# A change to a kernel

A Trainium2 kernel in raw Bass. Each change is traced through the code before it is run; then its result is given, and at the end why.

## The inputs

From the reference program:

~~~python
kernel_name = 'mk_seq_postln_d1_jaxref_r4_b46bf4'
~~~

The reference program's inputs, by name, type and shape:

~~~text
L0_attn_x: float32 [2, 2048, 256]
L0_attn_w_qkv: float32 [768, 256]
L0_attn_w_o: float32 [256, 256]
L0_attn_ln1_g: float32 [256]
L0_attn_ln1_b: float32 [256]
L0_attn_ln2_g: float32 [256]
L0_attn_ln2_b: float32 [256]
L0_attn_mlp_w1: float32 [1024, 256]
L0_attn_mlp_b1: float32 [1024]
L0_attn_mlp_w2: float32 [256, 1024]
L0_attn_mlp_b2: float32 [256]
L0_ffn_wqkv: float32 [2, 256, 1536]
L0_ffn_q_scale: float32 [2, 64]
L0_ffn_k_scale: float32 [2, 64]
L0_ffn_wo: float32 [2, 512, 256]
L0_ffn_ln_g: float32 [2, 256]
L0_ffn_ln_b: float32 [2, 256]
L0_ffn_w1: float32 [2, 256, 1364]
L0_ffn_b1: float32 [2, 1364]
L0_ffn_w2: float32 [2, 682, 256]
L0_ffn_b2: float32 [2, 256]
~~~

## The kernel

This version passes the check below. Parts that the changes do not touch are left out, as marked.

~~~python
from contextlib import ExitStack
import concourse.bass as bass
import numpy as np
from concourse import mybir
F32 = mybir.dt.float32
F32R = mybir.dt.float32r
ALU = mybir.AluOpType
ACT = mybir.ActivationFunctionType
AX = mybir.AxisListType
P = 128
B, SEQ, D = 2, 2048, 256
TOK = B * SEQ
NCH = TOK // P
U = 4
ITERS = NCH // U
KD = D // P
GT = 4 * P
NGRP = TOK // GT
LAYERS = 2
# ... lines 20 to 25 left out
        self.NH, self.DH = heads, dim
# ... lines 27 to 34 left out
        self.WCOLS = KD * self.QKV + self.KO * D
# ... lines 36 to 40 left out
ATT_A = Attention(heads=16, dim=16, rows=48, row_step=64, ahead=1)
ATT_B = Attention(heads=8, dim=64, rows=64, row_step=64, ahead=2)
class Mlp:
    def __init__(self, hidden, tile, gated):
        self.H, self.FT, self.gated = hidden, tile, gated
# ... lines 46 to 48 left out
        self.WCOLS = KD * self.IN + self.NF * D
MLP_A = Mlp(4 * D, P, False)
MLP_B = Mlp(int(D * 4 * 2 / 3), 114, True)
WA = max(ATT_A.WCOLS, ATT_B.WCOLS)
WM = max(MLP_A.WCOLS, MLP_B.WCOLS)
def build(nc, io):
    x_state = nc.dram_tensor("x_state", ((LAYERS + 1) * TOK, D), F32, kind="Internal").ap()
# ... lines 56 to 59 left out
    with ctx:
        def sbuf(name, shape, dt=F32, at=ctx):
            return at.enter_context(nc.sbuf_tensor(name, shape, dt))
        def sem(name):
            return ctx.enter_context(nc.semaphore(name))
        bank = [ctx.enter_context(nc.psum_tensor(f"bank{i}", [P, 512], F32)) for i in range(8)]
        work = bank[0:3]
# ... lines 67 to 71 left out
        wm_hi, wm_lo = sbuf("wm_hi", [P, WM], F32R), sbuf("wm_lo", [P, WM], F32R)
        ident = sbuf("ident", [P, P])
        zero_row = sbuf("zero_row", [P, 2, P])
        minus_half = sbuf("minus_half", [P, 16])
# ... lines 76 to 81 stand in the diff
        v_tok = [sbuf(f"v_tok{i}", [P, 512], at=at_ctx) for i in range(U)]
        masked = [sbuf(f"masked{i}", [P, 512], at=at_ctx) for i in range(2)]
        probs = [sbuf(f"probs{i}", [P, 512], at=at_ctx) for i in range(2)]
        pt = [sbuf(f"pt{i}", [P, 512], at=at_ctx) for i in range(2)]
        neg_max = sbuf("neg_max", [P, 16], at=at_ctx)
        row_sum = sbuf("row_sum", [P, 2, 16], at=at_ctx)
# ... lines 88 to 94 stand in the diff
        b_ctx = ExitStack()
        rope_in = sbuf("rope_in", [P, U, D], at=b_ctx)
        rope = sbuf("rope", [P, 4, 64], at=b_ctx)
        rope_scale = sbuf("rope_scale", [P, 4, 64], at=b_ctx)
        qk = [sbuf("q_tok", [P, 512], at=b_ctx), sbuf("k_tok", [P, 512], at=b_ctx)]
# ... lines 100 to 111 left out
        stats = sbuf("stats", [P, 6], at=a_ctx)
        mean_var = sbuf("mean_var", [P, 2], at=a_ctx)
        var_eps = sbuf("var_eps", [P, 1], at=a_ctx)
        rstd = sbuf("rstd", [P, 1], at=a_ctx)
        q_stack = sbuf("q_stack", [P, 16, 4, 16], F32R, a_ctx)
        k_stack = sbuf("k_stack", [P, 16, 4, 16], F32R, a_ctx)
        q_t_a = sbuf("q_t_a", [P, ATT_A.NT, P], F32R, a_ctx)
        k_t_a = sbuf("k_t_a", [P, ATT_A.NT, (U + 1) * P], F32R, a_ctx)
# ... lines 120 to 138 stand in the diff
        g_sum = [sbuf(f"g_sum{i}", [P, 4, D], at=m_ctx) for i in range(2)]
        g_new = sbuf("g_new", [P, 4, D], at=m_ctx)
        g_fin = sbuf("g_fin", [P, 4, D], at=m_ctx)
        m_ctx.close()
        consts_loaded = sem("consts_loaded")
# ... lines 144 to 146 left out
        wa_loaded, wm_loaded = sem("wa_loaded"), sem("wm_loaded")
        wa_split, wm_split = sem("wa_split"), sem("wm_split")
        wa_hi_done, wm_hi_done = sem("wa_hi_done"), sem("wm_hi_done")
        def sems(prefix, names):
# ... lines 151 to 169 stand in the diff
                if not isinstance(v, int):
                    eng.lower_val(v)
# ... lines 172 to 195 left out
        def sp_attention(sp, c, S, layer):
            gated = c is ATT_B
            def load(n_local, slot):
                rows = bass.ds(n_local * P, P) if not isinstance(n_local, int) else slice(n_local * P, n_local * P + P)
                if c is ATT_A:
                    sp.dma_start(x_in[:, slot, 0:2, :].rearrange("p a d -> p (a d)"),
                                 io["x"][rows, :]).then_inc(S[f"load{slot}"], 16)
                    return
                srow = bass.ds(layer * TOK + n_local * P, P)
                hrow = bass.ds(layer * (TOK + P) + n_local * P, P)
                s = S[f"load{slot}"]
                sp.dma_start(x_in[:, slot, 0:3:2, :], x_state[srow, :].rearrange("p (a d) -> p a d", a=2)).then_inc(s, 16)
                sp.dma_start(x_in[:, slot, 1, :], x_state_sh[hrow, :]).then_inc(s, 16)
                sp.dma_start(rope_in[:, slot, :], io["rope"][rows, :]).then_inc(s, 16)
            def prologue(base):
# ... lines 211 to 219 left out
                else:
                    sp.dma_start(mask[:], io["mask_b"]).then_inc(S["params"], 16)
                    sp.dma_start(mask0[:], io["mask_b"]).then_inc(S["params"], 16)
                    sp.dma_start(mask0_prev[:], io["mask_b0"]).then_inc(S["params"], 16)
                    sp.dma_start(rope_scale[:].rearrange("p a d -> p (a d)"),
                                 io["rope_scale"][bass.ds(layer * P, P), :]).then_inc(S["params"], 16)
# ... lines 226 to 232 left out
            def step(g, e, j, g_local, more):
                sp.wait_ge(S["y_ready"], g + 1)
                rows = bass.ds(g_local * P, P) if not isinstance(g_local, int) else slice(g_local * P, g_local * P + P)
                hrows = bass.ds(g_local * P + 1, P) if not isinstance(g_local, int) else \
                    slice(g_local * P + 1, g_local * P + 1 + P)
                sp.dma_start(x_mid[rows, :], y_out[:, e % 2, :]).then_inc(S[f"store{e % 2}"], 16)
                if gated:
# ... lines 240 to 245 stand in the diff
                sp.wait_ge(S[f"store{e}"], n * (NCH // 2) + n if layer is None else
# ... lines 247 to 275 stand in the diff
                                   1 if layer is None else layer + 2)
            base = 0 if layer is None else layer * NGRP
            def store(t_local, t):
                s = S["store"]
                if c is MLP_A:
                    sp.wait_ge(S["fin_ready"], t + 1)
                    sp.dma_start(token_rows(x_state, t_local * GT), g_fin[:]).then_inc(s, 16)
                    sp.dma_start(token_rows(x_state_sh, t_local * GT + 1, slice(0, P)), g_fin[:, :, P:D]).then_inc(s, 16)
                    return
                sp.dma_start(token_rows(x_state, (layer + 1) * TOK + t_local * GT), g_new[:]).then_inc(s, 16)
                sp.dma_start(token_rows(x_state_sh, (layer + 1) * (TOK + P) + t_local * GT + 1, slice(0, P)),
                             g_new[:, :, P:D]).then_inc(s, 16)
                sp.wait_ge(S["fin_ready"], t + 1)
                sp.dma_start(token_rows(io["out"], t_local * GT), g_fin[:]).then_inc(S["out_store"], 16)
            n = 32
            with sp.Fori(0, NGRP // 2 - 1) as i:
                t0 = sp.snap(i * 2) if layer is None else sp.snap(layer * NGRP + i * 2)
# ... lines 293 to 298 stand in the diff
                store(NGRP - 2 + e, base + NGRP - 2 + e)
            sp.wait_ge(S["store"], base * n + (n * NGRP + n))
            if c is MLP_B:
                sp.wait_ge(S["out_store"], base * 16 + (16 * NGRP + 16))
            at = SEQ if c is MLP_A else (layer + 1) * (TOK + P) + SEQ
            r = slice(at, at + 1) if isinstance(at, int) else bass.ds(at, 1)
            sp.dma_start(x_state_sh[r, :], zero_row[0:1, 1, :]).then_inc(zero_rows_stored, 16)
        @block.sync
        def _(sp):
            for e in range(2):
                sp.sem_inc(SA[f"store{e}"], 16)
                sp.sem_inc(SB[f"store{e}"], 32)
            sp.sem_inc(MA["store"], 32)
            sp.sem_inc(MB["store"], 32)
# ... lines 313 to 323 stand in the diff
                sp_attention(sp, ATT_B, SB, layer)
                sp_mlp(sp, MLP_B, MB, layer)
# ... lines 326 to 330 left out
        def pe_attention(pe, c, S, layer):
# ... lines 332 to 336 left out
            def project(n, part, n_before=None):
                if part == 0:
                    pe.wait_ge(S["h_hi"], n + 1)
                    pe.wait_ge(S["h_lo"], n + 1)
                if c is ATT_A:
# ... lines 342 to 344 left out
                    done = S[["q_proj", "v_proj"][part]]
                else:
# ... lines 347 to 349 left out
                    done = S[["q_proj", "k_proj", "v_proj"][part]]
# ... lines 351 to 353 left out
                mm.then_inc(done, 1)
            def transpose_x(m, slot):
                if c is ATT_A:
                    pe.wait_ge(S["z_ready"], m + 1)
                    src = z[:, :]
                else:
                    pe.wait_ge(S[f"load{slot}"], load_count(c, m, slot))
                    src = x_in[:, slot, 0:2, :].rearrange("p a d -> p (a d)")
                for k in range(KD):
                    mm = nc.tensor.transpose(work[1][:, k * P:k * P + P], src[:, k * P:k * P + P], ident[:])
                mm.then_inc(S["xt_ready"], 1)
            def transpose_tiles(bank_, source, tile0, done):
                for i in range(4):
                    mm = nc.tensor.transpose(bank_[:, i * P:i * P + P], source[:, (tile0 + i) * P:(tile0 + i + 1) * P],
                                             ident[:])
# ... lines 369 to 376 stand in the diff
                    pe.wait_ge(S["kt_copied"], n * 2 + (part - 1))
                src = (k_stack if part < 2 else q_stack)[:].rearrange("p h s d -> p (h s d)").bitcast(F32)
                transpose_tiles(work[1 + part % 2], src, 4 * (part % 2), S["kt_ready" if part < 2 else "qt_ready"])
            def transpose_qk(n, projected):
                for i, (rotated, squared, done) in enumerate((("q_rot", "q_squared", "qt_ready"),
                                                              ("k_rot", "k_squared", "kt_ready"))):
                    if projected is not None:
                        pe.wait_ge(S[squared], projected + 1)
# ... lines 385 to 406 left out
            def value_pair(g, e, p):
                by, k, per = evacuator(c, p)
# ... lines 409 to 449 left out
            def step_a(g, e, j, g_local, more):
                for p in range(c.NP):
# ... lines 452 to 461 left out
                    if p == 0:
                        pe.wait_ge(S["v_copied"], g + 1)
# ... lines 464 to 473 left out
                    if p == 6 and more[2]:
                        transpose_x(g + 2, (e + 2) % U)
# ... lines 476 to 481 stand in the diff
                for p in range(c.NP):
# ... lines 483 to 487 left out
                    if p == 0:
                        pe.wait_ge(S["v_copied"], g + 1)
# ... lines 490 to 497 left out
                if more[1]:
# ... lines 499 to 506 stand in the diff
        def evacuator(c, p):
# ... lines 508 to 514 stand in the diff
            w2_lo = wm_lo[:, KD * c.IN:c.WCOLS].rearrange("p (k n) -> p k n", k=c.NF)
            h_banks, xt_banks = bank[0:4], bank[4:6]
            y_banks = [bank[6:8], bank[2:4]]
            def transpose_z(t):
                pe.wait_ge(S["z_ready"], t + 1)
                for k in range(KD):
                    for i in range(4):
                        mm = nc.tensor.transpose(xt_banks[k][:, i * P:i * P + P], g_z[:, i, k * P:k * P + P], ident[:])
                mm.then_inc(S["xt_ready"], 1)
            def hidden(t, f, steady):
                r = c.rows[f]
                if c.gated:
                    if f >= 2:
                        pe.wait_ge(S["hid_ready"], t * c.NF + (f - 1))
# ... lines 529 to 542 left out
            def down(t, half):
                for f in range(c.NF):
                    r = c.rows[f]
                    if half == 0:
                        pe.wait_ge(S["u_hi"], t * c.NF + (f + 1))
                        if c.gated:
                            pe.wait_ge(S[["u_lo_dve", "u_lo_pool"][f % 2]], t * 3 + (f // 2 + 1))
# ... lines 550 to 555 left out
                mm.then_inc(S["y_ready"], 1)
            def group(t, more, steady=True):
                pe.wait_ge(S["h_hi"], t + 1)
                pe.wait_ge(S["h_lo"], t + 1)
                for f in range(c.NF):
                    hidden(t, f, steady)
                if more:
                    transpose_z(t + 1)
# ... lines 564 to 571 stand in the diff
                group(pe.snap(i + 0) if layer is None else pe.snap(layer * NGRP + i), True)
            group(base + (NGRP - 1), False)
        @block.tensor
        def _(pe):
            pe.wait_ge(consts_loaded, 16)
            pe_attention(pe, ATT_A, SA, None)
# ... lines 578 to 593 left out
        def dve_attention(v, c, S, layer):
# ... lines 595 to 599 left out
            def layer_norm_stats(m, slot):
                v.wait_ge(S[f"load{slot}"], load_count(c, m, slot))
                nc.vector.bn_stats(stats[:], x_in[:, slot, 0:2, :].rearrange("p a d -> p (a d)")).then_inc(S["ln_stats"], 1)
                wait_apart(v, (S["ln_stats"], m + 1))
                nc.vector.bn_aggr(mean_var[:], stats[:]).then_inc(S["ln_aggr"], 1)
                v.wait_ge(S["ln_aggr"], m + 1)
                nc.vector.tensor_scalar_add(var_eps[:], mean_var[:, 1:2], EPS).then_inc(S["ln_var"], 1)
            def normalize(m, slot):
                v.wait_ge(S["ln_rstd"], m + 1)
                nc.vector.tensor_scalar(z[:], x_in[:, slot, 0:2, :].rearrange("p a d -> p (a d)"), mean_var[:, 0:1], rstd[:], ALU.subtract,
                                        ALU.mult).then_inc(S["z_ready"], 1)
            def h_transposed(m):
                v.wait_ge(S["xt_ready"], m + 1)
                if c is ATT_A:
                    for k in range(KD):
                        ins = nc.vector.tensor_scalar(h32[:, k * P:k * P + P], work[1][:, k * P:k * P + P],
                                                      vec_a[:, k:k + 1], vec_a[:, 2 + k:3 + k], ALU.mult, ALU.add)
                    ins.then_inc(S["h32_ready"], 1)
                else:
                    v.wait_ge(S["h_hi"], m + 1)
# ... lines 620 to 633 stand in the diff
                                        ALU.add).then_inc(S["norm2_part"], 1)
                if i == 1:
                    v.wait_ge(S["norm2_part"], 2 * n + 2)
# ... lines 637 to 643 stand in the diff
            def scale_rotated(n):
                for i, summed, done in ((0, "q_parts", "q_rot"), (1, "k_parts", "k_rot")):
                    v.wait_ge(S[summed], 4 * n + 4)
                    v.wait_ge(S["rnorm_ready"], n + 1)
                    r = rnorm[:, 8 * i:8 * i + 8].unsqueeze(2).to_broadcast([P, c.NH, c.DH])
                    nc.vector.tensor_tensor(heads(rot[i][:]), heads(cos_part[i][:]), r, ALU.mult).then_inc(S[done], 1)
            def copy_q_t(n, half=0):
                v.wait_ge(S["qt_ready"], n * c.TB + (half + 1))
                q_t = q_t_a if c is ATT_A else q_t_b
                nc.vector.tensor_copy(q_t[:, 4 * half:4 * half + 4, :].rearrange("p t q -> p (t q)"),
                                      work[1 + half][:]).then_inc(S["qt_copied"], 1)
# ... lines 655 to 668 left out
            def copy_probs(g, p):
                by, k, per = evacuator(c, p)
# ... lines 671 to 688 left out
            def add_residual(g, e):
                v.wait_ge(S["wo_ready"], g + 1)
                per = 16 if c is ATT_A else 32
# ... lines 692 to 727 left out
            def step_a(g, e, j, g_local, more):
                before, ms = (e - 1) % U, (e + 2) % U
                for p in range(c.NP):
# ... lines 731 to 754 left out
                    if p == 6:
                        if more[1]:
# ... lines 757 to 765 stand in the diff
                for p in range(c.NP):
                    copy_probs(g, p)
# ... lines 768 to 773 left out
                    if p == 2 and more[2]:
                        norms(n, 1)
# ... lines 776 to 781 stand in the diff
                    it = layer * ITERS + (j + 2)
                normalize_heads(g, e)
                if more[1]:
                    mask_pair(g + 1, (e + 1) % U, 0, it)
                split_o(g)
                if more[1]:
# ... lines 788 to 793 stand in the diff
            x = qk[i][:].rearrange("p (h d) -> p h d", d=64)
            half = 32
            def table(a, lo, hi):
                return rope[:, a, lo:hi].unsqueeze(1).to_broadcast([P, 8, hi - lo])
            engine.tensor_tensor(cos_part[i][:].rearrange("p (h d) -> p h d", d=64), x, table(2 * i, 0, 64),
                                 ALU.mult).then_inc(done, 1)
            s = squares[i][:].rearrange("p (h d) -> p h d", d=64)
# ... lines 801 to 809 stand in the diff
                return g_in[slot][:, i, 0:2, :].rearrange("p a d -> p (a d)")
            def norm_stats(t, slot):
                v.wait_ge(S[f"load{slot}"], m_load_count(c, t, slot))
                for i in range(4):
                    ins = nc.vector.bn_stats(g_stats[:, i, :], ln_in(slot, i))
                ins.then_inc(S["stats"], 1)
                wait_apart(v, (S["stats"], t + 1))
                for i in range(4):
                    ins = nc.vector.bn_aggr(g_mv[:, i, :], g_stats[:, i, :])
                ins.then_inc(S["aggr"], 1)
                v.wait_ge(S["aggr"], t + 1)
                nc.vector.tensor_scalar_add(g_ve[:], g_mv[:, :, 1], EPS).then_inc(S["var"], 1)
            def normalize(t, slot):
                v.wait_ge(S["rstd"], t + 1)
                for i in range(4):
                    ins = nc.vector.tensor_scalar(g_z[:, i, :], ln_in(slot, i), g_mv[:, i, 0:1],
                                                  g_rstd[:, i:i + 1], ALU.subtract, ALU.mult)
                ins.then_inc(S["z_ready"], 1)
            def gain_bias(t):
                v.wait_ge(S["xt_ready"], t + 1)
                for k in range(KD):
                    nc.vector.tensor_scalar(g_h32[:, k, :], bank[4 + k][:], vec[:, g0c + k:g0c + k + 1],
                                            vec[:, g0c + 2 + k:g0c + 3 + k], ALU.mult, ALU.add).then_inc(S["h32_ready"], 1)
            def value(t, f):
# ... lines 834 to 839 left out
                nc.vector.scalar_tensor_tensor(hid[f % 2][0:r, :], bank[(2 * f + 1) % 4][0:r, :], vec[0:r, 4 + f:5 + f],
                                               gate[f % 2][0:r, :], ALU.add, ALU.mult).then_inc(S["hid_ready"], 1)
            def low(t, f):
# ... lines 843 to 845 left out
                if c.gated:
                    v.wait_ge(S["hid_ready"], t * c.NF + (f + 1))
                nc.vector.tensor_tensor(u_lo[0:r, f, :], src[f % 2][0:r, :], u_hi[0:r, f, :].bitcast(F32),
                                        ALU.subtract).then_inc(S["u_lo_dve"], 1)
            def second_product(t, slot):
                v.wait_ge(S["res_ready"], t + 1)
                if c is MLP_B:
                    v.wait_ge(S["store"], t * 32 + 32)
                for i in range(4):
                    if i % 2 == 0:
                        v.wait_ge(S["y_ready"], t * 2 + (i // 2 + 1))
                    y = bank[(6, 7, 2, 3)[i]]
# ... lines 858 to 863 stand in the diff
                for i in range(4):
                    ins = nc.vector.bn_stats(f_stats[:, i, :], g_sum[slot][:, i, :])
# ... lines 866 to 872 left out
            def finish(t, slot):
                if c is MLP_A:
                    v.wait_ge(S["store"], t * 32 + 32)
                else:
                    v.wait_ge(S["out_store"], t * 16 + 16)
# ... lines 878 to 882 left out
            def group(t, slot, more, steady=True):
                for f in range(c.NF):
# ... lines 885 to 894 left out
                    if f == 2 and more:
                        norm_stats(t + 1, 1 - slot)
                    if f == 4 and more:
                        normalize(t + 1, 1 - slot)
                if more:
# ... lines 900 to 909 stand in the diff
                for e in range(2):
                    group(t0 + e, 1 - e, True)
# ... lines 912 to 923 left out
        def split_high(a, hi, loaded, hi_done, cols, i, before):
            a.wait_ge(loaded, before * 16 + 16)
            at = piece(cols, i)
            nc.scalar.activation(hi[:, at], w_raw[:, at], ACT.Copy).then_inc(hi_done, 1)
        def act_attention(a, c, S, layer):
            k_t = k_t_a if c is ATT_A else k_t_b
            if c is ATT_A:
# ... lines 931 to 937 stand in the diff
                    a.wait_ge(S["h32_ready"], m + 1)
                    nc.scalar.activation(h_hi[:], h32[:], ACT.Copy).then_inc(S["h_hi"], 1)
                else:
                    a.wait_ge(S["xt_ready"], m + 1)
                    nc.scalar.activation(h_hi[:], work[1][:, 0:D], ACT.Copy).then_inc(S["h_hi"], 1)
            def copy_qkv(n, slot, part, steady=True):
# ... lines 944 to 954 stand in the diff
                    return
# ... lines 956 to 964 stand in the diff
                    nc.scalar.activation(v_tok[slot][:], work[0][:], ACT.Copy).then_inc(S["v_copied"], 1)
            def copy_k_t(n, slot, half=0):
                a.wait_ge(S["kt_ready"], n * c.TB + (half + 1))
                src = work[(1 + half) if c is ATT_A else 2][:].rearrange("p (t q) -> p t q", q=P)
# ... lines 969 to 971 left out
                nc.scalar.activation(k_t[:, rows, (slot + 1) * P:(slot + 2) * P], src, ACT.Copy).then_inc(S["kt_copied"], 1)
# ... lines 973 to 982 left out
            def copy_probs(g, p):
                by, k, per = evacuator(c, p)
# ... lines 985 to 1012 left out
            def step_a(g, e, j, g_local, more):
                ns = (e + 1) % U
                for p in range(c.NP):
# ... lines 1016 to 1028 left out
                        split_mlp_high(pieces_of_step(c, j, e)[p - 2])
                    if p == 6 and more[2]:
# ... lines 1031 to 1036 stand in the diff
                    copy_probs(g, p)
                    if p + 2 < c.NP:
# ... lines 1039 to 1047 left out
                    exponentials(g + 1, e + 1, 0)
                if more[3]:
# ... lines 1050 to 1057 stand in the diff
                nc.scalar.activation(g_h_hi[:], g_h32[:], ACT.Copy).then_inc(S["h_hi"], 1)
            def gates(t, f):
                r = c.rows[f]
                if c.gated:
                    a.wait_ge(S["in_ready"], t * (2 * c.NF) + (2 * f + 1))
                    if f >= 2:
                        a.wait_ge(S["hid_ready"], t * c.NF + (f - 1))
                    src = bank[(2 * f) % 4]
                else:
                    a.wait_ge(S["in_ready"], t * c.NF + (f + 1))
                    if f >= 2:
                        a.wait_ge(S["u_lo_dve"], t * c.NF + (f - 1))
                    src = bank[f % 4]
                nc.scalar.activation(gate[f % 2][0:r, :], src[0:r, :], ACT.Gelu,
                                     bias=vec[0:r, b0 + f:b0 + f + 1]).then_inc(S["gate_ready"], 1)
            def high(t, f):
                r = c.rows[f]
                src = hid if c.gated else gate
                a.wait_ge(S["hid_ready"] if c.gated else S["gate_ready"], t * c.NF + (f + 1))
                if f == 0:
                    pass
                nc.scalar.activation(u_hi[0:r, f, :], src[f % 2][0:r, :], ACT.Copy).then_inc(S["u_hi"], 1)
            def group(t, more, splits=False):
                gates(t, 0)
                for f in range(c.NF):
                    if f + 1 < c.NF:
                        gates(t, f + 1)
                    high(t, f)
                    for i in range(2 * f, min(SPLIT, 2 * f + 2)) if splits else []:
                        split_high(a, wa_hi, wa_loaded, wa_hi_done, ATT_B.WCOLS, i, 1 if layer is None else layer + 2)
# ... lines 1088 to 1094 stand in the diff
            group(base + (NGRP - 1), False)
        @block.scalar
        def _(a):
            act_attention(a, ATT_A, SA, None)
            act_mlp(a, MLP_A, MA, None)
# ... lines 1100 to 1102 left out
        def pool_attention(pool, c, S, layer):
            def set_start(base):
                wait_apart(pool, (S["load0"], 16 if layer is None else layer * (48 * ITERS) + 48))
                if c is ATT_B:
                    nc.gpsimd.memset(k_t_b[:, :, 0:P], 0.0).then_inc(S["phase_set"], 1)
                else:
                    nc.gpsimd.memset(q_stack[:].rearrange("p h s d -> p (h s d)").bitcast(F32), 0.0)
                    nc.gpsimd.memset(k_stack[:].rearrange("p h s d -> p (h s d)").bitcast(F32), 0.0).then_inc(
# ... lines 1111 to 1114 left out
                nc.gpsimd.tensor_tensor(rstd[:], var_eps[:], minus_half[:, 0:1], ALU.pow).then_inc(S["ln_rstd"], 1)
            def h_low(m):
                pool.wait_ge(S["h_hi"], m + 1)
                nc.gpsimd.tensor_tensor(h_lo[:], h32[:], h_hi[:].bitcast(F32), ALU.subtract).then_inc(S["h_lo"], 1)
# ... lines 1119 to 1133 left out
                nc.gpsimd.tensor_tensor(rnorm[:], norm2c[:], minus_half[:], ALU.pow).then_inc(S["rnorm_ready"], 1)
                pool.wait_ge(S["k_parts"], 4 * n + 3)
                nc.gpsimd.tensor_tensor(cos_part[1][:], cos_part[1][:], squares[1][:], ALU.add).then_inc(S["k_parts"], 1)
            def prologue(base):
# ... lines 1138 to 1143 left out
                else:
                    pool.wait_ge(S["params"], layer * 64 + 64)
# ... lines 1146 to 1149 left out
            def step(g, e, j, g_local, more):
# ... lines 1151 to 1154 left out
                elif more[2]:
                    tables(g + 2, (e + 2) % U, True)
# ... lines 1157 to 1163 stand in the diff
                pool.wait_ge(S["var"], t + 1)
                nc.gpsimd.tensor_tensor(g_rstd[:], g_ve[:], minus_half[:, 0:4], ALU.pow).then_inc(S["rstd"], 1)
            def h_low(t):
                pool.wait_ge(S["h_hi"], t + 1)
                nc.gpsimd.tensor_tensor(g_h_lo[:], g_h32[:], g_h_hi[:].bitcast(F32), ALU.subtract).then_inc(S["h_lo"], 1)
            def residual(t, slot, steady):
                pool.wait_ge(S[f"load{slot}"], m_load_count(c, t, slot))
# ... lines 1171 to 1178 left out
            def low(t, f):
                r = c.rows[f]
                pool.wait_ge(S["u_hi"], t * c.NF + (f + 1))
                nc.gpsimd.tensor_tensor(u_lo[0:r, f, :], hid[f % 2][0:r, :], u_hi[0:r, f, :].bitcast(F32),
                                        ALU.subtract).then_inc(S["u_lo_pool"], 1)
# ... lines 1184 to 1186 left out
            def group(t, slot, more, before=True, steady=True):
# ... lines 1188 to 1195 left out
                if c.gated:
                    low(t, 5)
# ... lines 1198 to 1206 stand in the diff
                t0 = pool.snap(i * 2 + 2) if layer is None else pool.snap(layer * NGRP + i * 2 + 2)
                for e in range(2):
                    group(t0 + e, e, True)
            group(base + (NGRP - 2), 0, True)
            for i in range(SPLIT):
                split_low(pool, nc.gpsimd, wa_lo, wa_hi, wa_hi_done, wa_split, ATT_B.WCOLS, i,
# ... lines 1213 to 1222 left out
def contraction_tiles(w, tile=P):
# ... lines 1224 to 1226 left out
    for i in range(tiles):
        part = w[i * tile:(i + 1) * tile]
# ... lines 1229 to 1246 left out
def rope_tables():
# ... lines 1248 to 1253 left out
    base = ((half + np.float32(0.4 * dim)) / np.float32(1.4 * dim)).astype(np.float32)
    power = ((t - SEQ // 2) / np.float32(window // 2)).astype(np.float32)
    scale = np.power(base[None, :], power[:, None]).astype(np.float32)
# ... lines 1257 to 1260 left out
def kernel(L0_attn_x, L0_attn_w_qkv, L0_attn_w_o, L0_attn_ln1_g, L0_attn_ln1_b, L0_attn_ln2_g, L0_attn_ln2_b,
# ... lines 1262 to 1296 left out
    arrays, io = {}, {}
    for name, arr in data.items():
        arrays[f"in_{name}"] = np.ascontiguousarray(arr)
        io[name] = nc.dram_tensor(f"in_{name}", arrays[f"in_{name}"].shape, F32, kind="ExternalInput").ap()
    io["out"] = nc.dram_tensor("out_x", (TOK, D), F32, kind="ExternalOutput").ap()
# ... lines 1302 to 1304 left out
~~~

## The check

Each version is built for the chip and then run in the instruction-level simulator with its race detector on. The run must end, and the outputs must be finite and agree with the reference within bounds. A version can fail by a data race, a semaphore race, a deadlock, NaN or inf, wrong values, a read of memory that it has not written, or a refusal by the build. The simulator fills memory that was never written with NaN and refuses most reads of bytes that still belong to an earlier tile. The race detector takes semaphore waits and drains, with what follows from them, as order. Queue order serves between TensorE's matmuls and transposes, except in the row-tile case below; on another engine it does not order a compute instruction's write after an earlier compute instruction's read, whatever the distance. It also counts as data races, when nothing orders them, two engines on one PSUM bank and 32-partition quadrant, reads included; two matmuls from different row tiles of one tiling mode into one bank and quadrant; and two Pool instructions in which different Q7 cores both read or both write the same 16 partitions, the cores being counted from each operand's start partition. A wait on an engine's compute instruction covers its earlier compute instructions. Most reads of SBUF or PSUM bytes last written under another tensor's name are refused, padding included.

## Change 1, to the kernel above

~~~diff
--- before.py
+++ after.py
@@ -76,6 +76,15 @@
         vec_a = sbuf("vec_a", [P, 16])
         vec_b = sbuf("vec_b", [P, 16])
         row_b2 = sbuf("row_b2", [P, D])
+        g_in = [sbuf(f"g_in{i}", [P, 4, 3, P]) for i in range(2)]
+        g_z = sbuf("g_z", [P, 4, D])
+        g_stats = sbuf("g_stats", [P, 4, 6])
+        g_mv = sbuf("g_mv", [P, 4, 2])
+        g_ve = sbuf("g_ve", [P, 4])
+        g_rstd = sbuf("g_rstd", [P, 4])
+        g_h32 = sbuf("g_h32", [P, KD, GT])
+        g_h_hi, g_h_lo = sbuf("g_h_hi", [P, KD, GT], F32R), sbuf("g_h_lo", [P, KD, GT], F32R)
+        y_out = sbuf("y_out", [P, 2, D])
         at_ctx = ExitStack()
         x_in = sbuf("x_in", [P, U, 3, P], at=at_ctx)
         h_hi, h_lo = sbuf("h_hi", [P, D], F32R, at_ctx), sbuf("h_lo", [P, D], F32R, at_ctx)
@@ -88,7 +97,6 @@
         inv_sum = sbuf("inv_sum", [P, 16], at=at_ctx)
         o_tok = sbuf("o_tok", [P, 512], at=at_ctx)
         o_hi, o_lo = sbuf("o_hi", [P, 512], F32R, at_ctx), sbuf("o_lo", [P, 512], F32R, at_ctx)
-        y_out = sbuf("y_out", [P, 2, D], at=at_ctx)
         mask = sbuf("mask", [P, 2 * P], at=at_ctx)
         mask0 = sbuf("mask0", [P, 2 * P], at=at_ctx)
         mask0_prev = sbuf("mask0_prev", [P, ITERS, P], at=at_ctx)
@@ -120,19 +128,11 @@
         a_ctx.close()
         at_ctx.close()
         m_ctx = ExitStack()
-        g_in = [sbuf(f"g_in{i}", [P, 4, 3, P], at=m_ctx) for i in range(2)]
         g_old = [sbuf(f"g_old{i}", [P, 4, D], at=m_ctx) for i in range(2)]
-        g_z = sbuf("g_z", [P, 4, D], at=m_ctx)
-        g_stats = sbuf("g_stats", [P, 4, 6], at=m_ctx)
-        g_mv = sbuf("g_mv", [P, 4, 2], at=m_ctx)
-        g_ve = sbuf("g_ve", [P, 4], at=m_ctx)
-        g_rstd = sbuf("g_rstd", [P, 4], at=m_ctx)
         f_stats = sbuf("f_stats", [P, 4, 6], at=m_ctx)
         f_mv = sbuf("f_mv", [P, 4, 2], at=m_ctx)
         f_ve = sbuf("f_ve", [P, 4], at=m_ctx)
         f_rstd = sbuf("f_rstd", [P, 4], at=m_ctx)
-        g_h32 = sbuf("g_h32", [P, KD, GT], at=m_ctx)
-        g_h_hi, g_h_lo = sbuf("g_h_hi", [P, KD, GT], F32R, m_ctx), sbuf("g_h_lo", [P, KD, GT], F32R, m_ctx)
         gate = [sbuf(f"gate{i}", [P, GT], at=m_ctx) for i in range(2)]
         hid = [sbuf(f"hid{i}", [P, GT], at=m_ctx) for i in range(2)]
         u_hi, u_lo = sbuf("u_hi", [P, 8, GT], F32R, m_ctx), sbuf("u_lo", [P, 8, GT], F32R, m_ctx)
@@ -151,19 +151,21 @@
             return {n: sem(f"{prefix}_{n}") for n in names.split()}
         att_names = """load0 load1 load2 load3 store0 store1 params phase_set
             ln_stats ln_aggr ln_var ln_rstd z_ready xt_ready h32_ready h_hi h_lo
-            q_proj k_proj v_proj q_hi k_hi q_lo k_lo q_copied k_copied v_copied q_squared k_squared norm2_part norm2_ready rnorm_ready
+            q_proj k_proj v_proj qk_hi qk_lo v_copied q_squared k_squared norm2_part norm2_ready rnorm_ready
             rope_ready q_parts k_parts q_rot k_rot qt_ready kt_ready qt_copied kt_copied
             mask0_ready scores_ready masked_ready probs_ready pt_ready pt_dve pt_act pv_done
             inv_ready o_ready ot_ready o_hi o_lo wo_ready y_ready"""
         SA = sems("a", " ".join(n for n in att_names.split() if n not in
-                                "k_proj q_copied k_copied q_squared k_squared norm2_part norm2_ready rnorm_ready rope_ready q_parts k_parts q_rot k_rot".split()))
+                                "k_proj q_squared k_squared norm2_part norm2_ready rnorm_ready rope_ready q_parts k_parts q_rot k_rot".split()))
         SB = sems("b", " ".join(n for n in att_names.split() if n not in
-                                "ln_stats ln_aggr ln_var ln_rstd z_ready h32_ready q_hi k_hi q_lo k_lo".split()))
-        mlp_names = """load0 load1 store out_store params stats aggr var rstd z_ready xt_ready h32_ready h_hi h_lo
+                                "ln_stats ln_aggr ln_var ln_rstd z_ready h32_ready qk_hi qk_lo".split()))
+        mlp_names = """load0 load1 old0 old1 store out_store params stats aggr var rstd z_ready xt_ready h32_ready h_hi h_lo
             in_ready gate_ready hid_ready u_hi u_lo_dve u_lo_pool y_ready y_added res_ready
             f_sum f_stats f_aggr f_var f_rstd fin_ready"""
-        MA = sems("ma", " ".join(n for n in mlp_names.split() if n not in ("hid_ready", "u_lo_pool")))
+        MA = sems("ma", " ".join(n for n in mlp_names.split() if n not in ("hid_ready", "u_lo_pool", "out_store")))
         MB = sems("mb", mlp_names)
+        def next_mlp(c):
+            return MLP_A if c is ATT_A else MLP_B
         def wait_apart(eng, *waits):
             values = [(s, v if isinstance(v, int) else eng.snap(v)) for s, v in waits]
             for _, v in values:
@@ -240,6 +242,12 @@
                     sp.dma_start(x_mid_sh[hrows, :], y_out[:, e % 2, P:D]).then_inc(S[f"store{e % 2}"], 16)
                 if not isinstance(j, int) or j < ITERS - 1:
                     load(g_local + U, e)
+                elif e == 0:
+                    n, used = (32 if gated else 16), 2 * GT // P // 2
+                    for i in range(2):
+                        sp.wait_ge(S[f"store{i}"], n * used + n if layer is None else
+                                   layer * (n * (NCH // 2)) + (n * used + n))
+                    sp_mlp(sp, next_mlp(c), MA if c is ATT_A else MB, layer, opening=True)
             attention_loop(sp, c, layer, prologue, step)
             n = 32 if gated else 16
             for e in range(2):
@@ -247,29 +255,34 @@
                            layer * (n * (NCH // 2)) + (n * (NCH // 2) + n))
             if gated:
                 sp.dma_start(x_mid_sh[SEQ:SEQ + 1, :], zero_row[0:1, 1, :]).then_inc(zero_rows_stored, 16)
-        def sp_mlp(sp, c, S, layer):
+        def sp_mlp(sp, c, S, layer, opening=False):
             def token_rows(ap, start, cols=slice(0, D)):
                 r = bass.ds(start, GT) if not isinstance(start, int) else slice(start, start + GT)
                 return ap[r, cols].rearrange("(c p) d -> p c d", p=P)
+            def load_old(t_local, slot):
+                sp.dma_start(g_old[slot][:], token_rows(io["x"] if c is MLP_A else x_state, t_local * GT)).then_inc(
+                    S[f"old{slot}"], 16)
             def load(t_local, slot):
                 s = S[f"load{slot}"]
                 halves = [g_in[slot][:, :, i, :] for i in range(3)]
                 if c is MLP_A:
                     sp.dma_start(g_in[slot][:, :, 0:2, :].rearrange("p c a d -> p c (a d)"),
                                  token_rows(x_mid, t_local * GT)).then_inc(s, 16)
-                    sp.dma_start(g_old[slot][:], token_rows(io["x"], t_local * GT)).then_inc(s, 16)
                     return
                 sp.dma_start(halves[0], token_rows(x_mid, t_local * GT, slice(0, P))).then_inc(s, 16)
                 sp.dma_start(halves[1], token_rows(x_mid_sh, t_local * GT, slice(0, P))).then_inc(s, 16)
                 sp.dma_start(halves[2], token_rows(x_mid, t_local * GT, slice(P, D))).then_inc(s, 16)
-                sp.dma_start(g_old[slot][:], token_rows(x_state, t_local * GT)).then_inc(s, 16)
-            load(0, 0)
-            if c is MLP_A:
-                sp.dma_start(row_b2[:], io["b2_a"]).then_inc(S["params"], 16)
-            else:
-                sp.dma_start(row_b2[:], io["b2_b"][bass.ds(layer * P, P), :]).then_inc(S["params"], 16)
-                sp.dma_start(vec_b[:], io["vec_b"][bass.ds(layer * P, P), :]).then_inc(S["params"], 16)
-            load(1, 1)
+            if opening:
+                load(0, 0)
+                if c is MLP_A:
+                    sp.dma_start(row_b2[:], io["b2_a"]).then_inc(S["params"], 16)
+                else:
+                    sp.dma_start(vec_b[:], io["vec_b"][bass.ds(layer * P, P), :]).then_inc(S["params"], 16)
+                    sp.dma_start(row_b2[:], io["b2_b"][bass.ds(layer * P, P), :]).then_inc(S["params"], 16)
+                load(1, 1)
+                return
+            load_old(0, 0)
+            load_old(1, 1)
             if c is MLP_B:
                 sp.wait_ge(zero_rows_stored, layer * 32 + 32)
             load_attention_weights(sp, io["w_att_b"][0:P, :] if c is MLP_A else io["w_att_b"][P:2 * P, :],
@@ -293,6 +306,7 @@
                 for e in range(2):
                     sp.wait_ge(S["f_sum"], t0 + (e + 1))
                     load(i * 2 + e + 2, e)
+                    load_old(i * 2 + e + 2, e)
                     store(i * 2 + e, t0 + e)
             for e in range(2):
                 sp.wait_ge(S["f_sum"], base + (NGRP - 1 + e))
@@ -313,11 +327,11 @@
             sp.sem_inc(MB["out_store"], 16)
             sp.dma_start(ident[:], io["ident"]).then_inc(consts_loaded, 16)
             sp.wait_ge(consts_set, 1)
-            sp_attention(sp, ATT_A, SA, None)
             sp.dma_start(x_mid_sh[0:1, :], zero_row[0:1, 0, :]).then_inc(first_zero_stored, 16)
             for l in range(LAYERS + 1):
                 at = l * (TOK + P)
                 sp.dma_start(x_state_sh[at:at + 1, :], zero_row[0:1, 0, :]).then_inc(first_zero_stored, 16)
+            sp_attention(sp, ATT_A, SA, None)
             sp.wait_ge(first_zero_stored, 16 * (LAYERS + 2))
             sp_mlp(sp, MLP_A, MA, None)
             with sp.Fori(0, LAYERS) as layer:
@@ -369,8 +383,7 @@
                 mm.then_inc(done, 1)
             def transpose_stack(n, part):
                 if part == 0:
-                    pe.wait_ge(S["q_lo"], n + 1)
-                    pe.wait_ge(S["k_lo"], n + 1)
+                    pe.wait_ge(S["qk_lo"], 2 * n + 2)
                 elif part == 1:
                     pe.wait_ge(S["v_copied"], n + 1)
                 else:
@@ -476,6 +489,7 @@
                 if not more[1]:
                     value_pair(g, e, c.NP - 1)
                     output(g, more)
+                    pe_mlp(pe, next_mlp(c), MA, layer, opening=True)
                     out_project(g)
             def step(g, e, j, g_local, more):
                 n = g + c.AHEAD
@@ -499,8 +513,11 @@
                     score_pair(g + 1, (e + 1) % U, 1)
                 if more[c.AHEAD + 1]:
                     transpose_x(n + 1, (e + c.AHEAD + 1) % U)
+                if not more[1]:
+                    pe_mlp(pe, next_mlp(c), MB, layer, opening=True)
                 out_project(g)
             attention_loop(pe, c, layer, prologue, step_a if c is ATT_A else step)
+            pe.wait_ge(S["y_ready"], NCH if layer is None else layer * NCH + NCH)
         def load_count(c, n, slot):
             per = 16 if c is ATT_A else 48
             return (n - slot) * (per // U) + per
@@ -508,7 +525,7 @@
             if c is ATT_A:
                 return ("pt_dve", p // 2, 4) if p % 2 == 0 else ("pt_act", p // 2, 4)
             return ("pt_dve", 0, 1) if p == 0 else ("pt_act", p - 1, 3)
-        def pe_mlp(pe, c, S, layer):
+        def pe_mlp(pe, c, S, layer, opening=False):
             w1_hi = wm_hi[:, 0:KD * c.IN].rearrange("p (k n) -> p k n", k=KD)
             w1_lo = wm_lo[:, 0:KD * c.IN].rearrange("p (k n) -> p k n", k=KD)
             w2_hi = wm_hi[:, KD * c.IN:c.WCOLS].rearrange("p (k n) -> p k n", k=c.NF)
@@ -564,8 +581,9 @@
                 down(t, 0)
                 down(t, 1)
             base = 0 if layer is None else pe.snap(layer * NGRP)
-            transpose_z(base)
-            pe.wait_ge(consts_loaded, 16)
+            if opening:
+                transpose_z(base)
+                return
             pe.wait_ge(wm_split, SPLIT if layer is None else layer * SPLIT + 2 * SPLIT)
             group(base, True, False)
             with pe.Fori(1, NGRP - 1) as i:
@@ -620,14 +638,13 @@
                     nc.vector.tensor_tensor(h_lo[:], work[1][:, 0:D], h_hi[:].bitcast(F32),
                                             ALU.subtract).then_inc(S["h_lo"], 1)
             def split_qk_low(n):
-                v.wait_ge(S["k_hi"], n + 1)
-                v.wait_ge(S["q_hi"], n + 1)
+                v.wait_ge(S["qk_hi"], 2 * n + 2)
                 q_src = work[1][:, 0:256].rearrange("p (h d) -> p h d", d=c.DH)
                 k_src = work[1][:, 256:512].rearrange("p (h d) -> p h d", d=c.DH)
                 nc.vector.scalar_tensor_tensor(q_stack[:, :, 2, :], q_src, c.DH ** -0.5, q_stack[:, :, 0, :].bitcast(F32),
-                                               ALU.mult, ALU.subtract).then_inc(S["q_lo"], 1)
+                                               ALU.mult, ALU.subtract).then_inc(S["qk_lo"], 1)
                 nc.vector.tensor_tensor(k_stack[:, :, 1, :], k_src, k_stack[:, :, 0, :].bitcast(F32),
-                                        ALU.subtract).then_inc(S["k_lo"], 1)
+                                        ALU.subtract).then_inc(S["qk_lo"], 1)
             def norms(n, i):
                 v.wait_ge(S[["q_squared", "k_squared"][i]], n + 1)
                 nc.vector.tensor_reduce(norm2[:, 8 * i:8 * i + 8], heads(squares[i][:]), AX.X,
@@ -637,7 +654,7 @@
                     nc.vector.tensor_scalar_max(norm2c[:], norm2[:], 1e-24).then_inc(S["norm2_ready"], 1)
             def rotate_q(n):
                 v.wait_ge(S["rope_ready"], n + 1)
-                v.wait_ge(S["q_copied"], n + 1)
+                v.wait_ge(S["q_squared"], n + 1)
                 rotate(nc.vector, 0, S["q_parts"])
                 v.wait_ge(S["q_parts"], 4 * n + 3)
                 nc.vector.tensor_tensor(cos_part[0][:], cos_part[0][:], squares[0][:], ALU.add).then_inc(S["q_parts"], 1)
@@ -757,9 +774,12 @@
                             copy_q_t(g + 1, 1)
                         if more[2]:
                             h_transposed(g + 2)
+                    if not more[1] and p in (5, 7):
+                        dve_mlp(v, next_mlp(c), MA, layer, opening=(p - 5) // 2)
                 if not more[1]:
                     normalize_heads(g, e)
                     split_o(g)
+                    dve_mlp(v, next_mlp(c), MA, layer, opening=2)
                     add_residual(g, e)
             def step(g, e, j, g_local, more):
                 n, m, ms = g + c.AHEAD, g + c.AHEAD + 1, (e + c.AHEAD + 1) % U
@@ -776,6 +796,8 @@
                         rotate_q(n)
                     if p == 3 and more[1]:
                         copy_q_t(g + 1)
+                    if not more[1] and p in (0, 3):
+                        dve_mlp(v, next_mlp(c), MB, layer, opening=p // 3)
                 it = None
                 if e == U - 1 and more[1]:
                     make_mask0(j + 1)
@@ -788,6 +810,8 @@
                     mask_pair(g + 1, (e + 1) % U, 1)
                 if more[c.AHEAD + 1]:
                     h_transposed(m)
+                if not more[1]:
+                    dve_mlp(v, next_mlp(c), MB, layer, opening=2)
                 add_residual(g, e)
             attention_loop(v, c, layer, prologue, step_a if c is ATT_A else step)
         def rotate(engine, i, done):
@@ -801,9 +825,9 @@
             engine.tensor_tensor(s[:, :, 0:half], x[:, :, half:64], table(2 * i + 1, 0, half), ALU.mult).then_inc(done, 1)
             engine.tensor_tensor(s[:, :, half:64], x[:, :, 0:half], table(2 * i + 1, half, 64), ALU.mult).then_inc(done, 1)
         def m_load_count(c, t, slot):
-            per = 32 if c is MLP_A else 64
+            per = 16 if c is MLP_A else 48
             return (t - slot) * (per // 2) + per
-        def dve_mlp(v, c, S, layer):
+        def dve_mlp(v, c, S, layer, opening=None):
             vec = vec_a if c is MLP_A else vec_b
             g0c = 4 if c is MLP_A else 0
             def ln_in(slot, i):
@@ -858,6 +882,7 @@
                     nc.vector.tensor_tensor(g_new[:, i, :], y[:, 0:D], g_sum[slot][:, i, :],
                                             ALU.add).then_inc(S["y_added"], 1)
                 v.wait_ge(S["y_added"], t * 4 + 4)
+                v.wait_ge(S[f"old{slot}"], (t - slot) * 8 + 16)
                 nc.vector.tensor_tensor(g_sum[slot][:], g_new[:], g_old[slot][:], ALU.add).then_inc(S["f_sum"], 1)
             def finish_stats(t, slot):
                 v.wait_ge(S["f_sum"], t + 1)
@@ -900,10 +925,15 @@
                     gain_bias(t + 1)
                 second_product(t, slot)
             base = 0 if layer is None else v.snap(layer * NGRP)
-            v.wait_ge(S["params"], 16 if layer is None else layer * 32 + 32)
-            norm_stats(base, 0)
-            normalize(base, 0)
-            gain_bias(base)
+            if opening == 0:
+                norm_stats(base, 0)
+            if opening == 1:
+                normalize(base, 0)
+            if opening == 2:
+                v.wait_ge(S["params"], 16 if layer is None else layer * 32 + 32)
+                gain_bias(base)
+            if opening is not None:
+                return
             group(base, 0, True, False)
             with v.Fori(0, NGRP // 2 - 1) as i:
                 t0 = v.snap(i * 2 + 1) if layer is None else v.snap(layer * NGRP + i * 2 + 1)
@@ -931,7 +961,7 @@
                 for i in range(SPLIT):
                     split_high(a, wa_hi, wa_loaded, wa_hi_done, c.WCOLS, i, 0)
             def split_mlp_high(i):
-                split_high(a, wm_hi, wm_loaded, wm_hi_done, (MLP_A if c is ATT_A else MLP_B).WCOLS, i,
+                split_high(a, wm_hi, wm_loaded, wm_hi_done, next_mlp(c).WCOLS, i,
                            0 if layer is None else layer + 1)
             def h_high(m):
                 if c is ATT_A:
@@ -944,11 +974,10 @@
                 if c is ATT_A:
                     if part == 0:
                         a.wait_ge(S["q_proj"], n + 1)
-                        for i, scale, out, done in ((0, c.DH ** -0.5, q_stack[:, :, 0:2, :], "q_hi"),
-                                                    (1, 1.0, k_stack[:, :, 0:3:2, :], "k_hi")):
+                        for i, scale, out in ((0, c.DH ** -0.5, q_stack[:, :, 0:2, :]), (1, 1.0, k_stack[:, :, 0:3:2, :])):
                             src = work[1][:, i * 256:i * 256 + 256].rearrange("p (h d) -> p h d", d=c.DH)
                             nc.scalar.activation(out, src.unsqueeze(2).to_broadcast([P, c.NH, 2, c.DH]), ACT.Copy,
-                                                 scale=scale).then_inc(S[done], 1)
+                                                 scale=scale).then_inc(S["qk_hi"], 1)
                     elif part == 1:
                         a.wait_ge(S["v_proj"], n + 1)
                         nc.scalar.activation(v_tok[slot][:, 0:c.OC], work[2][:, 0:c.OC], ACT.Copy).then_inc(S["v_copied"], 1)
@@ -956,9 +985,9 @@
                 if part < 2:
                     if steady:
                         a.wait_ge(S[["q_parts", "k_parts"][part]], 4 * n)
-                    proj, copied, squared = (("q_proj", "q_copied", "q_squared"), ("k_proj", "k_copied", "k_squared"))[part]
+                    proj, squared = (("q_proj", "q_squared"), ("k_proj", "k_squared"))[part]
                     a.wait_ge(S[proj], n + 1)
-                    nc.scalar.activation(qk[part][:], work[1 + part][:], ACT.Copy).then_inc(S[copied], 1)
+                    nc.scalar.activation(qk[part][:], work[1 + part][:], ACT.Copy)
                     nc.scalar.activation(squares[part][:], work[1 + part][:], ACT.Square).then_inc(S[squared], 1)
                 else:
                     a.wait_ge(S["v_proj"], n + 1)
@@ -1031,6 +1060,7 @@
                         h_high(g + 2)
                 if not more[1]:
                     o_high(g)
+                    act_mlp(a, next_mlp(c), MA, layer, opening=True)
             def step(g, e, j, g_local, more):
                 n, ns = g + 2, (e + 2) % U
                 for p in range(c.NP):
@@ -1050,8 +1080,10 @@
                     h_high(g + 3)
                 if more[1]:
                     exponentials(g + 1, e + 1, 1)
+                else:
+                    act_mlp(a, next_mlp(c), MB, layer, opening=True)
             attention_loop(a, c, layer, prologue, step_a if c is ATT_A else step)
-        def act_mlp(a, c, S, layer):
+        def act_mlp(a, c, S, layer, opening=False):
             vec, b0 = (vec_a, 8) if c is MLP_A else (vec_b, 10)
             def h_high(t):
                 a.wait_ge(S["h32_ready"], t * KD + KD)
@@ -1088,7 +1120,9 @@
                 if more:
                     h_high(t + 1)
             base = 0 if layer is None else a.snap(layer * NGRP)
-            h_high(base)
+            if opening:
+                h_high(base)
+                return
             with a.Fori(0, NGRP - 2) as i:
                 group(a.snap(i + 0) if layer is None else a.snap(layer * NGRP + i), True)
             group(base + (NGRP - 2), True, True)
@@ -1157,7 +1191,7 @@
                     rotate_k(g + 2, True)
                 for i in pieces_of_step(c, j, e):
                     split_low(pool, nc.gpsimd, wm_lo, wm_hi, wm_hi_done, wm_split,
-                              (MLP_A if c is ATT_A else MLP_B).WCOLS, i, 0 if layer is None else layer + 1)
+                              next_mlp(c).WCOLS, i, 0 if layer is None else layer + 1)
             attention_loop(pool, c, layer, prologue, step)
         def pool_mlp(pool, c, S, layer):
             def inverse_std(t):
@@ -1198,9 +1232,9 @@
                 if more:
                     h_low(t + 1)
             base = 0 if layer is None else pool.snap(layer * NGRP)
-            pool.wait_ge(S["params"], 16 if layer is None else layer * 32 + 32)
             inverse_std(base)
             h_low(base)
+            pool.wait_ge(S["params"], 16 if layer is None else layer * 32 + 32)
             group(base, 0, True, False, False)
             group(base + 1, 1, True, True, False)
             with pool.Fori(0, NGRP // 2 - 2) as i:
~~~

### Trace

1. The hunks, in order.
- g_in, g_z, g_stats, g_mv, g_ve, g_rstd, g_h32, g_h_hi, g_h_lo leave `m_ctx` and y_out leaves `at_ctx`; all become permanent.
- Semaphores: q_hi/k_hi merge to qk_hi, q_lo/k_lo to qk_lo; q_copied and k_copied go; old0/old1 arrive; MA loses out_store. `next_mlp` is new.
- SP: at the last j, e == 0, an opening loads g_in[0], row_b2, vec_b, g_in[1]. g_old gets its own loads. The zero-row DMAs move before attention A.
- PE: transpose_z(base) into banks 4, 5 moves before the last out_project; a y_ready wait ends attention.
- DVE: opening 0/1/2 inside the last step; load counts 16/48; a wait on old{slot}.
- ACT: the first h_high moves into the last step; copy semaphores are dropped.
- Pool: the params wait moves below h_low(base).

2. Space. Net permanent growth is g_in 12288, g_z 4096, g_h32/hi/lo 12288, y_out 2048 and small ones, about 31 KB. Weights: WA = 4096 words and WM = 2*1364 + 6*256 = 4264 words, hi and lo, with one raw buffer of WM words assumed: about 84 KB. Attention buffers without y_out come to about 41 KB, plus about 35 KB for the A or B part. The sum is near 195 KB, against about 208 KB usable by the Trainium skill's SBUF page. Some declarations are left out, but the margin is over 10 KB. Semaphores change by -2 (SA), -2 (SB), +1 (MA), +2 (MB), so the total falls.

3. Merged counts. ACT's two copies per n each increment qk_hi, so `2 * n + 2` is met only by both. DVE's q and k subtractions each increment qk_lo; PE waits 2n+2. One engine increments each, in order. In B, `rotate_q` now waits q_squared, incremented by the Square that follows the copy into qk on ACT; a wait on a compute instruction covers the engine's earlier compute instructions, so qk[0] is written. Left-out lines that might name k_copied cannot be checked.

4. Do the early loads read finished rows? For A, n = 16 and used = 2*512/128/2 = 4, so store0 and store1 must reach 80: the initial 16 plus four stores each, chunks 0 to 7, rows 0..1023. Groups 0 and 1 need exactly those. For B, n = 32 gives 160, with `layer * 512` added, two DMAs per chunk. Could later stores fill an early count? SP has issued 15 stores on parity 0 and 14 on parity 1 by g = 28, and each y_out slot's next write must follow its previous store, so the first four landed long before. x_mid_sh rows 0..1023 are chunks 0 to 7 shifted by one plus row 0, whose zero is awaited through first_zero_stored before MLP A. Row SEQ belongs to group 4, loaded later, after the zero_rows_stored wait. Chunks 28 to 31 are disjoint rows.

5. Split load counts. MLP_A g_in: 16 per load, wait (t-slot)*8+16: t=0 gives 16, t=2 gives 32, t=7 on slot 1 gives 64. MLP_B: 48, t=8 gives 192+48 = 240 after four loads of 48. old{slot}: t=0 16, t=2 32, t=8 80; matches four loads per slot and layer. g_old is rewritten after f_sum t+1, whose increment sits on its reader. Params: 16 for A, 32 per layer for B, full totals. row_b2 and vec_b are overwritten during the next attention, after SP saw every f_sum of the previous MLP, which follows res_ready and the gates.

6. Does the removed order "loads after attention" expose an aliased buffer? Pool's residual now waits on an early load, and presumably writes g_sum, which is in `m_ctx`. But Pool first runs `h_low(base)`, which waits h_hi from ACT, which waits h32_ready from DVE's gain_bias, after split_o and xt_ready. Offsets in m_ctx: g_old 0..8192, gate and hid to about 16.5K, u_hi to 32.9K, u_lo to 49.3K, g_sum0/1 49.3K..57.5K. In A those bytes are about k_stack, q_t_a and the start of k_t_a; in B q_tok/k_tok, cos_part and squares. Their last readers precede transpose_z on PE or split_o on DVE, so the chain covers them. Still alive at that moment are x_in (0..6K) and o_hi/o_lo (31K..35K): not touched by g_sum.

7. What of gate, hid, u_hi? ACT's gates wait in_ready, from PE's hidden, which follows the added `pe.wait_ge(S["y_ready"], NCH ...)`: 32 for A, layer*32+32 for B. That covers add_residual and out_project. g_old's DMA follows SP's wait for all stores, hence the last x_in read. y_out is no longer aliased, so stores in flight are safe from the early MLP work.

8. Deadlock? DVE in A, last g: at p=5 norm_stats (load0, issued three steps earlier), at p=7 normalize waits rstd. Pool gives it after its attention loop, whose last pieces need wm_hi_done from ACT at p >= 2 of an earlier step. Then normalize_heads, split_o, gain_bias. PE: value_pair, output, transpose_z (z_ready already issued), out_project. ACT: o_high, h_high. Each wait points to an earlier issue, no cycle. In B p=0 and p=3 serve NP = 4; whether ACT's B pieces precede o_high is left out. The indexing by p in A suggests they stand in the loop.

9. PSUM banks 4 and 5. transpose_z writes both while ACT and DVE may read the o-transpose bank, and gain_bias reads both while PE writes the out_project bank. Scores, probability transposes and the value bank are already consumed once output has passed o_ready. Where the o-transposes and out_project write is named in lines left out, so this cannot be closed. The placement before out_project, with the added y_ready wait protecting banks 0 to 3, fits a layout that keeps both outside 4 and 5.

10. Reuse of now-permanent buffers. g_mv: earlier normalize increments z_ready, PE's transpose waits it, DVE's gain_bias waits xt_ready, so the next bn_aggr is ordered. g_z follows the same xt_ready. g_h32's readers ACT and Pool feed PE by h_hi and h_lo before y_ready, which DVE awaits. Operands keep engines and dtypes; Pool touches no PSUM.

11. Weighing. No printed line yields a fault. The riskiest new access is Pool's residual write into aliased space, closed by `pool.wait_ge(S["h_hi"], t + 1)` in h_low(base); next is the bank 4/5 use, resting on unseen assignments. The forecast is a pass, with a bank race as the main alternative.

Verdict before the run: it passes the check (chance of passing: 77 in 100).

### Result

The version passed the check.

## Why change 1 passed

A near version failed with a data race:

~~~text
PsumBankConflict: PSUM bank conflict (core 0): PE WRITE(bank0) and the earlier DVE READ(bank0) both use PSUM bank 0, partitions 0-31, and nothing orders them: the earlier instruction is DVE instruction #1633 and engine PE is only synchronized with DVE instructions through #1632.
Prior Instruction I-6269 : DVE TensorTensor wait:S[a_store1]>=256 out=[dt.float32@y_out_set+256:[[512, 128], [1, 256]]] in=[dt.float32@bank0_set:[[512, 128], [1, 256]], dt.float32@x_in_set+1152:[[1536, 128], [1, 256]]] op=AluOpType.add  update:S[a_y_ready]++1
[cut]
~~~

From that version to this one:

~~~diff
--- before.py
+++ after.py
@@ -85,4 +85,5 @@
         g_h32 = sbuf("g_h32", [P, KD, GT])
         g_h_hi, g_h_lo = sbuf("g_h_hi", [P, KD, GT], F32R), sbuf("g_h_lo", [P, KD, GT], F32R)
+        y_out = sbuf("y_out", [P, 2, D])
         at_ctx = ExitStack()
         x_in = sbuf("x_in", [P, U, 3, P], at=at_ctx)
@@ -97,5 +98,4 @@
         o_tok = sbuf("o_tok", [P, 512], at=at_ctx)
         o_hi, o_lo = sbuf("o_hi", [P, 512], F32R, at_ctx), sbuf("o_lo", [P, 512], F32R, at_ctx)
-        y_out = sbuf("y_out", [P, 2, D], at=at_ctx)
         mask = sbuf("mask", [P, 2 * P], at=at_ctx)
         mask0 = sbuf("mask0", [P, 2 * P], at=at_ctx)
@@ -518,4 +518,5 @@
                 out_project(g)
             attention_loop(pe, c, layer, prologue, step_a if c is ATT_A else step)
+            pe.wait_ge(S["y_ready"], NCH if layer is None else layer * NCH + NCH)
         def load_count(c, n, slot):
             per = 16 if c is ATT_A else 48
~~~

The riskiest spot is the seam between attention A and the MLP on PE. `dve_mlp(v, next_mlp(c), MA, layer, opening=2)` now issues `gain_bias` before the last `add_residual(g, e)`. The chain that lets PE start `hidden`, `h32_ready` to `h_hi` and `h_lo`, therefore no longer covers the residual's read of `work[0]`, which is bank 0, also the first of `h_banks = bank[0:4]`. In the kernel before the change, the MLP's statistics, `normalize` and `gain_bias` followed `add_residual` on DVE, so the same chain covered it.

The passing version adds `pe.wait_ge(S["y_ready"], NCH if layer is None else layer * NCH + NCH)`. The near version lacks it, and its message matches: DVE #1633 reads bank0 and increments `a_y_ready`, while PE is synchronized only through #1632. The wait `a_store1>=256` is 16 + 15*16, so the instruction is the residual of g = 31. The PE writer is likely the first MLP matmul; its instruction is not printed.

The deciding rule is the checker's: two engines on one bank and quadrant need an order. The Trainium skill's PSUM page gives the same hazard on the chip.

Moving `y_out` out of `at_ctx` removes its overlap with MLP buffers, which the PE wait does not protect from a store still reading. That hazard alone was not run.

The trace in hindsight. Step 7 decided it: the added `y_ready` wait, 32 for A, "covers add_residual and out_project"; step 9 ties it to "banks 0 to 3".

Step 10's "before y_ready, which DVE awaits" holds for the next MLP's opening, which follows the last `second_product`, but not between groups of one MLP: `gain_bias(t + 1)` stands before `second_product(t, slot)`, where DVE waits the MLP's `y_ready`. There the order comes from `v.wait_ge(S["xt_ready"], t + 1)`: PE issues `transpose_z(t + 1)` after its waits on `h_hi` and `h_lo` for t.

Steps 2, 3, 6, 8 and 9 rested partly on left-out lines. The pass settles, for the simulator, the space, the B-side ACT order and the bank 4 and 5 doubt.

To carry over. When a prologue is hoisted above the last instruction of the previous phase on one engine, list which waits used to cover that instruction, and check that its PSUM bank and its output buffer still have an order of their own.
